# A change to a kernel

A Trainium2 kernel in raw Bass. Each change is traced through the code before it is run; then its result is given, and at the end why.

## The inputs

From the reference program:

~~~python
kernel_name = 'mk_prb_d1_jaxref_r8_4c4b40'
~~~

The reference program's inputs, by name, type and shape:

~~~text
L0_attn_hidden: float32 [1, 2048, 128]
L0_attn_norm1_w: float32 [128]
L0_attn_norm2_w: float32 [128]
L0_attn_g_wq: float32 [128, 128]
L0_attn_g_kv_down: float32 [128, 32]
L0_attn_g_k_up: float32 [32, 32]
L0_attn_g_v_up: float32 [32, 32]
L0_attn_g_wo: float32 [128, 128]
L0_attn_l_wq: float32 [128, 128]
L0_attn_l_wk: float32 [128, 32]
L0_attn_l_wv: float32 [128, 32]
L0_attn_l_wo: float32 [128, 128]
L0_ffn_w_gate: float32 [352, 128]
L0_ffn_w_up: float32 [352, 128]
L0_ffn_w_down: float32 [128, 352]
~~~

## The kernel

This version passes the check below. Parts that the changes do not touch are left out, as marked.

~~~python
from contextlib import ExitStack
import numpy as np
import concourse.bass as bass
from concourse import mybir
ALU = mybir.AluOpType
ACT = mybir.ActivationFunctionType
AX_X = mybir.AxisListType.X
F32 = mybir.dt.float32
F16 = mybir.dt.float16
I32 = mybir.dt.int32
P = 128
S = 2048
D = 128
NH, NKV, HD = 16, 4, 8
GH = NH // NKV
LAT = 32
WIN = 32
FF = 352
CH = 512
NC = S // CH
CT = CH // P
NT = S // P
QC = NH * HD
KC = NKV * HD
SLOT = 4 * HD
QW = P - WIN
NW = CH // QW + 1
LQ = CH - (NW - 1) * QW
QB = 16
RPT = 88
QK_SCALE = 64.0
EXP_SCALE = float(1.0 / (QK_SCALE * QK_SCALE * np.sqrt(np.float32(HD))))
LN_EPS, RMS_EPS = 1e-5, 1e-6
NP_SLOTS = 4
FFN_TILES = [[], [0, 1, 2], [3, 4, 5, 6, 7], [8, 9, 10, 11, 12, 13], [14, 15]]
def window(c, w):
    if w < NW - 1:
        return c * CH + QW * w, QW * w, QW
    return WIN + (c + 1) * CH - P, CH - LQ, LQ
def plan():
    schedule, steps, groups = [], [], []
    state = {"pending": None, "delayed": []}
    def emit(*item):
        schedule.append(item)
    def finish_step(n):
        emit("pv", n)
        if steps[n]["last"]:
            g = steps[n]["group"]
            emit("o_copy", g)
            state["delayed"].append([2, ("o_turn", g)])
    def tick():
        for d in state["delayed"]:
            d[0] -= 1
        while state["delayed"] and state["delayed"][0][0] <= 0:
            emit(*state["delayed"].pop(0)[1])
    def step(kind, c, g, kb, last):
        if kb == 0:
            groups.append((kind, c, g))
        n = len(steps)
        steps.append(dict(kind=kind, c=c, g=g, kb=kb, last=last, group=len(groups) - 1,
                          masked=kind == "local" or kb >= CT * c))
        emit("qk", n)
        if state["pending"] is not None:
            finish_step(state["pending"])
        state["pending"] = n
        tick()
    def flush():
        if state["pending"] is not None:
            finish_step(state["pending"])
        state["pending"] = None
        while state["delayed"]:
            emit(*state["delayed"].pop(0)[1])
    def prep(kind, c):
        return [("norm", kind, c), ("turn_x", kind, c), ("proj", kind, c), ("rope", kind, c)] + [
            ("stack", kind, c, g) for g in range(NKV)]
# ... lines 76 to 88 left out
    def merge(a, b):
        out, j = [], 0
        for i, x in enumerate(a):
            out.append(x)
            while j < len(b) and j * len(a) < (i + 1) * len(b):
                out.append(b[j])
                j += 1
        return out + b[j:]
    def wo(kind, c):
        return [("wo_turn", kind, c), ("wo", kind, c)]
    def ordered(c):
        if c == 0:
            p = prep("global", 1)
            return [p[:3], p[3:4], p[4:], [("ffn_weights",)]]
        tiles = FFN_TILES[c]
        n = len(tiles) // 3
        f = [ffn_run(tiles[:n]), ffn_run(tiles[n:2 * n]), ffn_run(tiles[2 * n:])]
        p, q = prep("local", c - 1), prep("global", c + 1) if c + 1 < NC else []
        return [merge(wo("global", c - 1) + p[:3], f[0]), p[3:], merge(q, f[1]),
                f[2][:len(f[2]) // 2] + wo("local", c - 1) + f[2][len(f[2]) // 2:]]
    for x in [("weights",)] + prep("global", 0):
        emit(*x)
    for c in range(NC):
        fill = ordered(c)
        for g in range(NKV):
            n, f, j = CT * (c + 1), fill[g], 0
            for kb in range(n):
                step("global", c, g, kb, kb == n - 1)
                while kb >= min(3, n - 1) and j < len(f) and (j < (kb - 2) * len(f) / max(1, n - 3) or kb == n - 1):
                    emit(*f[j])
                    j += 1
            if c and g in (1, 2):
# ... lines 121 to 145 left out
JOBS = {"weights": 2, "turn_x": 1, "proj": 2, "stack": 1, "o_turn": 1, "wo_turn": 1, "wo": 1,
        "ffn_weights": 3, "quant_x": 1, "gate_up": 2, "turn_h": 1, "down": 1}
def build(nc, x, norm1_w, norm2_w, g_wq, g_kv_down, g_k_up, g_v_up, g_wo, l_wq, l_wk, l_wv, l_wo,
          w_gate, w_up, w_down, rope_tables, out):
    SCHEDULE, STEPS, GROUPS = plan()
    def n_jobs(item):
        return JOBS.get(item[0], 0) + (item[:2] == ("proj", "local"))
    job_of, jobs = {}, 0
    nth = {}
    seen = {}
    for item in SCHEDULE:
        job_of[item] = jobs
        jobs += n_jobs(item)
        nth[item] = seen.get(item[0], 0)
        seen[item[0]] = nth[item] + 1
    masked_before = [sum(s["masked"] for s in STEPS[:n + 1]) for n in range(len(STEPS))]
    last_step = {s["group"]: n for n, s in enumerate(STEPS) if s["last"]}
    group_at = {g: G for G, g in enumerate(GROUPS)}
    x_v = x.rearrange("a (c t p) d -> c p (a t) d", c=NC, p=P)
    out_v = out.rearrange("a (c t p) d -> c p (a t) d", c=NC, p=P)
    with ExitStack() as ctx:
        def sb(name, shape, dt=F32):
            return ctx.enter_context(nc.sbuf_tensor(name, shape, dt))
        def psum(name, shape, dt=F32):
            return ctx.enter_context(nc.psum_tensor(name, shape, dt))
        def sem(name):
            return ctx.enter_context(nc.semaphore(name))
        scores = psum("scores", [P, GH, CH])
        o_acc = psum("o_acc", [P, 2, CH])
        scratch = psum("scratch", [P, 2, CH])
        x_sb = sb("x_sb", [P, NT, D])
        xn = sb("xn", [P, NT, D])
        x1 = sb("x1", [P, CT, D])
        y = sb("y", [P, 2, CT, D])
        rope_sb = sb("rope_sb", [P, 2, NT, 2 * HD])
        ident = sb("ident", [P, P])
        ident16 = sb("ident16", [P, P], F16)
        wq_raw = {"global": sb("g_wq_raw", [P, QC]), "local": sb("l_wq_raw", [P, QC])}
# ... lines 184 to 187 left out
        nw = {"global": sb("n1w", [P, 1]), "local": sb("n2w", [P, 1])}
        w_qkv = {"global": sb("g_wqkv", [P, QC + 2 * KC]), "local": sb("l_wqkv", [P, QC + 2 * KC])}
        wo_sb = {"global": sb("g_wo_sb", [P, D]), "local": sb("l_wo_sb", [P, D])}
        xr = sb("xr", [P, CT, D])
        xT = {"global": sb("xTg", [P, CH]), "local": sb("xTl", [P, WIN + S])}
        raw = sb("raw", [P, CT, QC + KC])
        rot_a = sb("rot_a", [P, CT, QC + KC])
        rot_b = sb("rot_b", [P, CT, QC + KC])
# ... lines 196 to 203 left out
        ny = sb("ny", [P, CT * (NH + NKV)])
        nt_ = sb("nt_", [P, CT * (NH + NKV)])
        nu = sb("nu", [P, CT * (NH + NKV)])
        QT = {k: [sb(f"QT_{k}{g}", [P, 2 * CH], F16) for g in range(NKV)] for k in ("global", "local")}
        KT = {k: [sb(f"KT_{k}{g}", [P, WIN * (k == "local") + S], F16) for g in range(NKV)]
              for k in ("global", "local")}
        V = {"global": sb("Vg", [P, NT, NKV, 32]), "local": sb("Vl", [P, NC * NW, NKV, 32])}
        probs = sb("probs", [P, NP_SLOTS, GH, CH])
        o_sb = sb("o_sb", [P, 2, CH])
        rden = sb("rden", [P, CT * GH])
        att = {"global": sb("att_g", [P, CT, D]), "local": sb("att_l", [P, CT, D])}
        attT = sb("attT", [P, CH])
        wgu_raw = sb("wgu_raw", [RPT, 2 * FF // RPT, D])
# ... lines 217 to 223 left out
        h2 = sb("h2", [P, FF])
        hq = sb("hq", [P, 2, FF])
        hqT = sb("hqT", [P, 3, P])
        qn = [sb(f"qn{i}", [P, 2 * FF // RPT * D]) for i in range(2)]
        qs = [sb(f"qs{i}", [P, 2 * FF // RPT * D // QB]) for i in range(3)]
        x_loaded = [sem(f"x_loaded{c}") for c in range(NC)]
        attn_w_loaded = sem("attn_w_loaded")
        rope_loaded = sem("rope_loaded")
        ffn_w_loaded = sem("ffn_w_loaded")
        y_stored = sem("y_stored")
# ... lines 234 to 237 left out
        scratch_emptied = sem("scratch_emptied")
# ... lines 239 to 241 left out
        pv_done = sem("pv_done")
        o_copied = sem("o_copied")
        xr_ready = sem("xr_ready")
        tok_ready = sem("tok_ready")
        y_ready = sem("y_ready")
        wq_ready = sem("wq_ready")
        xq_ready = sem("xq_ready")
# ... lines 249 to 252 left out
        def _(sp):
            sp.dma_start(x_sb[:, 0:CT, :], x_v[0]).then_inc(x_loaded[0], 16)
            sp.dma_start(kvd_raw[:], g_kv_down).then_inc(attn_w_loaded, 16)
            sp.dma_start(kvup[:, 0:KC], g_k_up).then_inc(attn_w_loaded, 16)
            sp.dma_start(kvup[:, KC:2 * KC], g_v_up).then_inc(attn_w_loaded, 16)
            sp.dma_start(wq_raw["global"][:], g_wq).then_inc(attn_w_loaded, 16)
            sp.dma_start(nw["global"][:], norm1_w.rearrange("(d a) -> d a", a=1)).then_inc(attn_w_loaded, 16)
            sp.dma_start(nw["local"][:], norm2_w.rearrange("(d a) -> d a", a=1)).then_inc(attn_w_loaded, 16)
            for c in range(1, NC):
                sp.dma_start(x_sb[:, CT * c:CT * (c + 1), :], x_v[c]).then_inc(x_loaded[c], 16)
            nblk = FF // RPT
            sp.dma_start(wgu_raw[:, 0:nblk, :], w_gate.rearrange("(a p) d -> p a d", p=RPT)).then_inc(ffn_w_loaded, 16)
            sp.dma_start(wgu_raw[:, nblk:, :], w_up.rearrange("(a p) d -> p a d", p=RPT)).then_inc(ffn_w_loaded, 16)
            sp.dma_start(wd_raw[:], w_down).then_inc(ffn_w_loaded, 16)
            for c in range(NC):
                sp.wait_ge(y_ready, c + 1)
                sp.dma_start(out_v[c], x_sb[:, CT * c:CT * (c + 1), :]).then_inc(y_stored, 16)
            sp.wait_ge(y_stored, 16 * NC)
        @block.gpsimd
        def _(pool):
            n = [0]
            def order(ins):
                n[0] += 1
                ins.then_inc(pool_done, 1)
                pool.wait_ge(pool_done, n[0])
            order(nc.gpsimd.memset(ident[:], 0.0))
            order(nc.gpsimd.affine_select(out=ident[:], in_=ident[:], compare_op=ALU.not_equal, fill=1.0, base=0,
                                          pattern=[[-1, P]], channel_multiplier=1))
            nc.gpsimd.tensor_copy(ident16[:], ident[:]).then_inc(consts_ready, 1)
            order(nc.gpsimd.memset(V["global"][:], 0.0))
            nc.gpsimd.memset(V["global"][:, :, :, HD:HD + 1], 1.0).then_inc(consts_ready, 1)
            order(nc.gpsimd.memset(V["local"][:], 0.0))
            nc.gpsimd.memset(V["local"][:, :, :, HD:HD + 1], 1.0).then_inc(consts_ready, 1)
            order(nc.gpsimd.memset(xT["local"][:, 0:WIN], 0.0))
            for g in range(NKV):
                last = nc.gpsimd.memset(KT["local"][g][:, 0:WIN], 0.0)
                if g < NKV - 1:
                    order(last)
            last.then_inc(consts_ready, 1)
            def keep(ap, pattern, base, mult, strict=False):
                return nc.gpsimd.affine_select(out=ap, in_=ap, compare_op=ALU.is_gt if strict else ALU.is_ge,
                                               fill=0.0, base=base, pattern=pattern, channel_multiplier=mult)
            for item in SCHEDULE:
                if item[0] != "qk" or not STEPS[item[1]]["masked"]:
                    continue
                s = STEPS[item[1]]
                pr = probs[:, item[1] % NP_SLOTS]
                pool.wait_ge(exp_done, 2 * item[1] + 2)
                if s["kind"] == "global":
                    off = P * (s["kb"] - CT * s["c"])
                    keep(pr[:, :, off:off + P], [[0, GH], [1, P]], 0, -1).then_inc(masked, 1)
                    continue
                body = pr[:, :, 0:QW * (NW - 1)].rearrange("p h (w q) -> p h w q", q=QW)
                tail = pr[:, :, QW * (NW - 1):CH]
                order(keep(body, [[0, GH], [0, NW - 1], [1, QW]], WIN, -1))
                order(keep(body, [[0, GH], [0, NW - 1], [-1, QW]], 0, 1, strict=True))
                if s["c"] == 0:
                    order(keep(pr[:, :, 0:QW], [[0, GH], [0, QW]], -WIN, 1))
                order(keep(tail, [[0, GH], [1, LQ]], P - LQ, -1))
                keep(tail, [[0, GH], [-1, LQ]], WIN - (P - LQ), 1, strict=True).then_inc(masked, 1)
        @block.scalar
        def _(act):
            act.dma_start(rope_sb[:], rope_tables).then_inc(rope_loaded, 16)
            act.dma_start(wq_raw["local"][:], l_wq).then_inc(attn_w_loaded, 16)
            act.dma_start(wkv_raw[:, 0:KC], l_wk).then_inc(attn_w_loaded, 16)
            act.dma_start(wkv_raw[:, KC:2 * KC], l_wv).then_inc(attn_w_loaded, 16)
            act.dma_start(wo_sb["global"][:], g_wo).then_inc(attn_w_loaded, 16)
            act.dma_start(wo_sb["local"][:], l_wo).then_inc(attn_w_loaded, 16)
            for item in SCHEDULE:
                if item[0] == "qk":
                    n = item[1]
                    s = STEPS[n]
                    off = max(0, P * (s["kb"] - CT * s["c"])) if s["kind"] == "global" else 0
                    for pair in range(2):
                        act.wait_ge(scores_ready, 2 * n + pair + 1)
                        if n >= NP_SLOTS and pair == 0:
                            act.wait_ge(pv_done, n - NP_SLOTS + 1)
                        nc.scalar.activation(probs[:, n % NP_SLOTS, 2 * pair:2 * pair + 2, off:CH],
                                             scores[:, 2 * pair:2 * pair + 2, off:CH],
                                             ACT.Exp, scale=EXP_SCALE).then_inc(exp_done, 1)
                elif item[0] == "gate_up":
                    t, j = nth[item], job_of[item]
                    act.wait_ge(scratch_ready, j + 1)
                    nc.scalar.activation(e_gate[:, t % 2, :], scratch[:, j % 2, 0:FF], ACT.Exp,
                                         scale=-1.0).then_inc(gate_exp, 1)
        @block.tensor
        def _(pe):
            def claim(j):
                if j >= 2:
                    pe.wait_ge(scratch_emptied, j - 1)
                return scratch[:, j % 2, :]
            def emptied(item):
                pe.wait_ge(scratch_emptied, job_of[item] + n_jobs(item))
            pe.wait_ge(consts_ready, 1)
            for item in SCHEDULE:
# ... lines 348 to 355 left out
                elif kind == "turn_x":
                    b = claim(j)
                    pe.wait_ge(xr_ready, nth[item] + 1)
                    for t in range(CT):
                        mm = nc.tensor.transpose(b[:, P * t:P * (t + 1)], xr[:, t, :], ident[:])
                    mm.then_inc(scratch_ready, 1)
                elif kind == "proj":
                    _, k, c = item
                    emptied(("weights",))
                    emptied(("turn_x", k, c))
                    xTc = xT[k][:] if k == "global" else xT[k][:, WIN + CH * c:WIN + CH * (c + 1)]
                    width = QC + 2 * KC if k == "global" else QC + KC
                    for half in range(2):
                        b = claim(j + half)
                        for i in range(2):
                            t = 2 * half + i
                            mm = nc.tensor.matmul(b[:, width * i:width * (i + 1)], xTc[:, P * t:P * (t + 1)],
                                                  w_qkv[k][:, 0:width], start=True, stop=True)
                        mm.then_inc(scratch_ready, 1)
                    if k == "local":
                        if c == 0:
                            pe.wait_ge(consts_ready, 4)
                        b = claim(j + 2)
                        for w in range(NW):
                            k0 = window(c, w)[0]
                            mm = nc.tensor.matmul(b[:, KC * w:KC * (w + 1)], xT[k][:, k0:k0 + P],
                                                  w_qkv[k][:, QC + KC:QC + 2 * KC], start=True, stop=True)
                        mm.then_inc(scratch_ready, 1)
                elif kind == "stack":
                    _, k, c, g = item
                    b = claim(j).bitcast(F16)
                    pe.wait_ge(tok_ready, nth[item] // NKV + 1)
                    for t in range(CT):
                        nc.tensor.transpose(b[:, P * t:P * (t + 1)],
                                            q_stack[:, t * NH + GH * g:t * NH + GH * (g + 1), :], ident16[:])
                    for t in range(CT):
                        mm = nc.tensor.transpose(b[:, CH + P * t:CH + P * (t + 1)],
                                                 k_rep[:, t * NKV + g, :, :], ident16[:])
                    mm.then_inc(scratch_ready, 1)
                elif kind == "qk":
                    n = item[1]
                    s = STEPS[n]
                    k, c, g, kb = s["kind"], s["c"], s["g"], s["kb"]
                    emptied(("stack", k, c, g))
                    for pair in range(2):
                        if n >= 1:
                            pe.wait_ge(exp_done, 2 * n - 1 + pair)
                        if k == "global":
                            off = max(0, P * (kb - CT * c))
                            for i in (2 * pair, 2 * pair + 1):
                                rows = slice(SLOT * i, SLOT * (i + 1))
                                mm = nc.tensor.matmul(scores[:, i, off:CH], KT[k][g][rows, P * kb:P * (kb + 1)],
                                                      QT[k][g][rows, CH * (c % 2) + off:CH * (c % 2 + 1)], start=True, stop=True)
                        else:
                            for w in range(NW):
                                k0, q0, nq = window(c, w)
                                for i in (2 * pair, 2 * pair + 1):
                                    rows = slice(SLOT * i, SLOT * (i + 1))
                                    mm = nc.tensor.matmul(scores[:, i, q0:q0 + nq], KT[k][g][rows, k0:k0 + P],
                                                          QT[k][g][rows, CH * (c % 2) + q0:CH * (c % 2) + q0 + nq],
                                                          start=True, stop=True)
                        mm.then_inc(scores_ready, 1)
                elif kind == "pv":
                    n = item[1]
                    s = STEPS[n]
                    k, c, g, kb, G = s["kind"], s["c"], s["g"], s["kb"], s["group"]
                    if kb == 0 and G >= 2:
                        pe.wait_ge(o_copied, G - 1)
                    if s["masked"]:
                        pe.wait_ge(masked, masked_before[n])
                    else:
                        pe.wait_ge(exp_done, 2 * n + 2)
# ... lines 428 to 434 left out
                                                  skip_group_check=True)
                    else:
                        for w in range(NW):
                            _, q0, nq = window(c, w)
                            for i in range(GH):
                                mm = nc.tensor.matmul(o_acc[32 * i:32 * i + 32, G % 2, q0:q0 + nq],
                                                      V[k][:, NW * c + w, g, :], pr[:, i, q0:q0 + nq],
                                                      start=True, stop=True)
                    mm.then_inc(pv_done, 1)
                elif kind == "o_turn":
                    G = item[1]
                    b = claim(j)
                    pe.wait_ge(o_copied, G + 1)
                    for t in range(CT):
                        mm = nc.tensor.transpose(b[:, P * t:P * (t + 1)], o_sb[:, G % 2, P * t:P * (t + 1)], ident[:])
                    mm.then_inc(scratch_ready, 1)
                elif kind == "wo_turn":
                    _, k, c = item
# ... lines 453 to 457 left out
                elif kind == "wo":
# ... lines 459 to 461 left out
                    for t in range(CT):
                        mm = nc.tensor.matmul(b[:, P * t:P * (t + 1)], attT[:, P * t:P * (t + 1)], wo_sb[k][:],
                                              start=True, stop=True)
                    mm.then_inc(scratch_ready, 1)
                elif kind == "ffn_weights":
                    nblk = FF // RPT
                    pe.wait_ge(wq_ready, 1)
                    for m in range(2):
                        b = claim(j + m)
                        for a in range(nblk):
                            mm = nc.tensor.transpose(b[:, RPT * a:RPT * (a + 1)], wgu_raw[:, nblk * m + a, :],
                                                     ident[0:RPT, 0:RPT])
                        mm.then_inc(scratch_ready, 1)
                    b = claim(j + 2)
                    pe.wait_ge(wq_ready, 2)
                    for a in range(3):
                        m = min(P, FF - P * a)
                        mm = nc.tensor.transpose(b[0:m, P * a:P * (a + 1)], wd_raw[:, P * a:P * a + m], ident[:])
                    mm.then_inc(scratch_ready, 1)
                elif kind == "quant_x":
                    b = claim(j)
                    pe.wait_ge(xq_ready, nth[item] + 1)
                    for t in range(CT):
                        mm = nc.tensor.transpose(b[:, P * t:P * (t + 1)], xq[:, t, :], ident[:])
                    mm.then_inc(scratch_ready, 1)
                elif kind == "gate_up":
                    t = item[1]
# ... lines 489 to 509 left out
        def _(dve):
            count = [0]
            def order(ins):
                count[0] += 1
                ins.then_inc(dve_done, 1)
                dve.wait_ge(dve_done, count[0])
            v = nc.vector
            def rsqrt(n):
                a, b, t, u = nx[:, 0:n], ny[:, 0:n], nt_[:, 0:n], nu[:, 0:n]
                order(v.tensor_scalar(t.bitcast(I32), a.bitcast(I32), 1, None, ALU.logical_shift_right))
                order(v.tensor_scalar(b.bitcast(I32), t.bitcast(I32), -1.0, float(0x5F3759DF), ALU.mult, ALU.add))
                for _ in range(3):
                    order(v.tensor_tensor(t, b, b, ALU.mult))
                    order(v.scalar_tensor_tensor(u, t, -0.5, a, ALU.mult, ALU.mult))
                    order(v.scalar_tensor_tensor(b, u, 1.5, b, ALU.add, ALU.mult))
            def fp4(dst, src, parts, n):
                nb = n // QB
                amax, sc, ri = (q[0:parts, 0:nb] for q in qs)
                a, c = qn[0][0:parts, 0:n], qn[1][0:parts, 0:n]
                def blocks(ap):
                    return ap.rearrange("p (b k) -> p b k", k=QB)
                def wide(ap):
                    return ap.rearrange("p (b k) -> p b k", k=1).to_broadcast([parts, nb, QB])
                order(v.tensor_reduce(amax, blocks(src), AX_X, ALU.max, apply_absolute_value=True))
                order(v.tensor_scalar(sc, amax, 1.0 / 6.0, 1e-12, ALU.mult, ALU.max))
                order(v.reciprocal(ri, sc))
                order(v.tensor_scalar(ri, ri, 1.0 - 2.0 ** -24, None, ALU.mult))
                order(v.tensor_tensor(blocks(a), blocks(src), wide(ri), ALU.mult))
                order(v.tensor_scalar(c.bitcast(I32), a.bitcast(I32), 0x7F800000, None, ALU.bitwise_and))
                order(v.tensor_scalar(c, c, 1.0, 1.5 * 2.0 ** 22, ALU.max, ALU.mult))
                order(v.tensor_tensor(a, a, c, ALU.add))
                order(v.tensor_tensor(a, a, c, ALU.subtract))
                return v.tensor_tensor(blocks(dst), blocks(a), wide(sc), ALU.mult)
            def job(j):
                dve.wait_ge(scratch_ready, j + 1)
                return scratch[:, j % 2, :]
            def heads(ap):
                return ap.rearrange("p (h i two) -> p h two i", two=2, i=HD // 2)
            def paired(ap):
                return ap.rearrange("p (h two i) -> p h two i", two=2, i=HD // 2)
            def along(ap, n):
                return ap.rearrange("p (t a) -> p t a", a=1).to_broadcast([P, ap.shape[1], n])
            for item in SCHEDULE:
# ... lines 553 to 561 left out
                    v.tensor_scalar(paired(g_w[:, 0:QC]), heads(wq_raw["global"][:]), n1, None, ALU.mult)
                    v.tensor_scalar(paired(l_w[:, 0:QC]), heads(wq_raw["local"][:]), n2, None, ALU.mult)
# ... lines 564 to 592 left out
                    v.tensor_tensor(xr[:], src, along(ny[:, 0:CT], D), ALU.mult).then_inc(xr_ready, 1)
                elif kind == "turn_x":
                    _, k, c = item
                    xTc = xT[k][:] if k == "global" else xT[k][:, WIN + CH * c:WIN + CH * (c + 1)]
                    b = job(j)
                    v.tensor_copy(xTc, b).then_inc(scratch_emptied, 1)
                elif kind == "proj":
                    _, k, c = item
                    width = QC + 2 * KC if k == "global" else QC + KC
                    for half in range(2):
                        b = job(j + half)[:, 0:2 * width].rearrange("p (t n) -> p t n", n=width)
                        last = v.tensor_copy(raw[:, 2 * half:2 * half + 2, :], b[:, :, 0:QC + KC])
                        if k == "global":
                            if c == 0 and half == 0:
                                dve.wait_ge(consts_ready, 2)
                            for i in range(2):
                                last = v.tensor_copy(V[k][:, CT * c + 2 * half + i, :, 0:HD],
                                                     b[:, i, QC + KC:].rearrange("p (g d) -> p g d", d=HD))
                        last.then_inc(scratch_emptied, 1)
                    if k == "local":
                        if c == 0:
                            dve.wait_ge(consts_ready, 3)
                        b = job(j + 2)[:, 0:NW * KC].rearrange("p (w d) -> p w d", d=HD)
                        v.tensor_copy(V[k][:, NW * c:NW * (c + 1)].rearrange("p w g d -> p (w g) d")[:, :, 0:HD],
                                      b).then_inc(scratch_emptied, 1)
                    dve.wait_ge(scratch_emptied, j + n_jobs(item))
                elif kind == "rope":
                    _, k, c = item
                    if k == "global" and c == 0:
                        dve.wait_ge(rope_loaded, 16)
                    nhk, half = NH + NKV, HD // 2
                    raw_h = raw[:].rearrange("p t (h d) -> p (t h) d", d=HD)
# ... lines 625 to 635 left out
                        def all_heads(lo, hi):
                            return table[:, t:t + 1, lo:hi].to_broadcast([P, nhk, hi - lo])
# ... lines 638 to 659 left out
                    v.tensor_copy(k_rep[:], k_stack[:].rearrange("p (n a) s -> p n a s", a=1).to_broadcast(
                        [P, CT * NKV, GH, SLOT])).then_inc(tok_ready, 1)
                elif kind == "stack":
                    _, k, c, g = item
                    pad = WIN * (k == "local")
                    b = job(j).bitcast(F16)
                    v.tensor_copy(QT[k][g][:, CH * (c % 2):CH * (c % 2 + 1)], b[:, 0:CH])
                    v.tensor_copy(KT[k][g][:, pad + CH * c:pad + CH * (c + 1)],
                                  b[:, CH:2 * CH]).then_inc(scratch_emptied, 1)
                elif kind == "o_copy":
                    G = item[1]
                    dve.wait_ge(pv_done, last_step[G] + 1)
                    v.tensor_copy(o_sb[:, G % 2, :], o_acc[:, G % 2, :]).then_inc(o_copied, 1)
                elif kind == "o_turn":
# ... lines 674 to 676 left out
                    for t in range(CT):
                        last = v.tensor_tensor(
                            att[k][:, t, GH * HD * g:GH * HD * (g + 1)].rearrange("p (h d) -> p h d", d=HD),
                            b[:, GH * t:GH * (t + 1), 0:HD], along(rden[:, GH * t:GH * (t + 1)], HD), ALU.mult)
                    last.then_inc(scratch_emptied, 1)
                elif kind == "wo_turn":
                    v.tensor_copy(attT[:], job(j)).then_inc(scratch_emptied, 1)
                elif kind == "wo":
                    _, k, c = item
                    b = job(j).rearrange("p (t d) -> p t d", d=D)
                    if k == "global":
                        v.tensor_tensor(x1[:], xn[:, CT * c:CT * (c + 1), :], b, ALU.add).then_inc(scratch_emptied, 1)
                        dve.wait_ge(scratch_emptied, j + 1)
                    else:
                        v.tensor_tensor(y[:, c % 2], x1[:], b, ALU.add).then_inc(scratch_emptied, 1)
                        dve.wait_ge(scratch_emptied, j + 1)
                elif kind == "final":
                    c = item[1]
                    v.tensor_tensor(x_sb[:, CT * c:CT * (c + 1), :], y[:, c % 2], x_sb[:, CT * c:CT * (c + 1), :],
                                    ALU.add).then_inc(y_ready, 1)
                elif kind == "ffn_weights":
                    dve.wait_ge(ffn_w_loaded, 48)
                    flat = wgu_raw[:].rearrange("p a d -> p (a d)")
                    fp4(flat, flat, RPT, 2 * FF // RPT * D).then_inc(wq_ready, 1)
                    dve.wait_ge(wq_ready, 1)
                    fp4(wd_raw[:], wd_raw[:], P, FF).then_inc(wq_ready, 1)
                    for m in range(2):
                        v.tensor_copy(wguT[:, FF * m:FF * (m + 1)], job(j + m)[:, 0:FF]).then_inc(scratch_emptied, 1)
                    b = job(j + 2).rearrange("p (a d) -> p a d", d=D)
                    tail = FF - 2 * P
                    v.tensor_copy(wdT[:, 0:2, :], b[:, 0:2, :])
                    v.tensor_copy(wdT[0:tail, 2, :], b[0:tail, 2, :]).then_inc(scratch_emptied, 1)
                elif kind == "quant_x":
                    c = item[1]
# ... lines 711 to 736 left out
INS = ["L0_attn_hidden", "L0_attn_norm1_w", "L0_attn_norm2_w", "L0_attn_g_wq", "L0_attn_g_kv_down",
       "L0_attn_g_k_up", "L0_attn_g_v_up", "L0_attn_g_wo", "L0_attn_l_wq", "L0_attn_l_wk", "L0_attn_l_wv",
       "L0_attn_l_wo", "L0_ffn_w_gate", "L0_ffn_w_up", "L0_ffn_w_down"]
def rope_constants():
    tables = np.zeros((P, 2, NT, 2 * HD), np.float32)
    for b, base in enumerate((1000000.0, 10000.0)):
        inv = (np.float32(1.0) / np.float32(base) ** (np.arange(0, HD, 2, dtype=np.float32) / np.float32(HD)))
        angle = np.arange(S, dtype=np.float32)[:, None] * inv.astype(np.float32)[None, :]
        cos, sin = np.cos(angle), np.sin(angle)
        rows = np.concatenate([cos, cos, -sin, sin], axis=1)
        tables[:, b] = rows.reshape(NT, P, 2 * HD).transpose(1, 0, 2)
    return tables
def kernel(**inputs):
    import concourse.bacc as bacc
    from concourse.bass_utils import run_bass_kernel_spmd
    nc = bacc.Bacc("TRN2", target_bir_lowering=False, num_devices=1)
    arrays = {f"in_{n}": np.ascontiguousarray(inputs[n]) for n in INS}
    arrays["rope_tables"] = rope_constants()
    args = [nc.dram_tensor(n, a.shape, mybir.dt.from_np(a.dtype), kind="ExternalInput").ap()
            for n, a in arrays.items()]
    out = nc.dram_tensor("out", (1, S, D), F32, kind="ExternalOutput").ap()
    build(nc, *args, out)
    r = run_bass_kernel_spmd(nc, [arrays], core_ids=[0])
    return r.results[0]["out"]
~~~

## The check

Each version is built for the chip and then run in the instruction-level simulator with its race detector on. The run must end, and the outputs must be finite and agree with the reference within bounds. A version can fail by a data race, a semaphore race, a deadlock, NaN or inf, wrong values, a read of memory that it has not written, or a refusal by the build. The simulator fills memory that was never written with NaN and refuses most reads of bytes that still belong to an earlier tile. The race detector takes semaphore waits and drains, with what follows from them, as order. Queue order serves between TensorE's matmuls and transposes, except in the row-tile case below; on another engine it does not order a compute instruction's write after an earlier compute instruction's read, whatever the distance. It also counts as data races, when nothing orders them, two engines on one PSUM bank and 32-partition quadrant, reads included; two matmuls from different row tiles of one tiling mode into one bank and quadrant; and two Pool instructions in which different Q7 cores both read or both write the same 16 partitions, the cores being counted from each operand's start partition. A wait on an engine's compute instruction covers its earlier compute instructions. Most reads of SBUF or PSUM bytes last written under another tensor's name are refused, padding included.

## Change 1, to the kernel above

~~~diff
--- before.py
+++ after.py
@@ -32,14 +32,15 @@
 EXP_SCALE = float(1.0 / (QK_SCALE * QK_SCALE * np.sqrt(np.float32(HD))))
 LN_EPS, RMS_EPS = 1e-5, 1e-6
 NP_SLOTS = 4
+PV_LAG = 2
 FFN_TILES = [[], [0, 1, 2], [3, 4, 5, 6, 7], [8, 9, 10, 11, 12, 13], [14, 15]]
-def window(c, w):
+def window(w):
     if w < NW - 1:
-        return c * CH + QW * w, QW * w, QW
-    return WIN + (c + 1) * CH - P, CH - LQ, LQ
+        return QW * w, QW * w, QW
+    return WIN + CH - P, CH - LQ, LQ
 def plan():
     schedule, steps, groups = [], [], []
-    state = {"pending": None, "delayed": []}
+    state = {"pending": [], "delayed": []}
     def emit(*item):
         schedule.append(item)
     def finish_step(n):
@@ -60,14 +61,13 @@
         steps.append(dict(kind=kind, c=c, g=g, kb=kb, last=last, group=len(groups) - 1,
                           masked=kind == "local" or kb >= CT * c))
         emit("qk", n)
-        if state["pending"] is not None:
-            finish_step(state["pending"])
-        state["pending"] = n
+        state["pending"].append(n)
+        if len(state["pending"]) > PV_LAG:
+            finish_step(state["pending"].pop(0))
         tick()
     def flush():
-        if state["pending"] is not None:
-            finish_step(state["pending"])
-        state["pending"] = None
+        while state["pending"]:
+            finish_step(state["pending"].pop(0))
         while state["delayed"]:
             emit(*state["delayed"].pop(0)[1])
     def prep(kind, c):
@@ -114,7 +114,8 @@
             n, f, j = CT * (c + 1), fill[g], 0
             for kb in range(n):
                 step("global", c, g, kb, kb == n - 1)
-                while kb >= min(3, n - 1) and j < len(f) and (j < (kb - 2) * len(f) / max(1, n - 3) or kb == n - 1):
+                lead = min(PV_LAG + 2, n - 1)
+                while kb >= lead and j < len(f) and (j < (kb - lead + 1) * len(f) / max(1, n - lead) or kb == n - 1):
                     emit(*f[j])
                     j += 1
             if c and g in (1, 2):
@@ -159,6 +160,7 @@
         nth[item] = seen.get(item[0], 0)
         seen[item[0]] = nth[item] + 1
     masked_before = [sum(s["masked"] for s in STEPS[:n + 1]) for n in range(len(STEPS))]
+    PREPS = [item[1:3] for item in SCHEDULE if item[0] == "norm"]
     last_step = {s["group"]: n for n, s in enumerate(STEPS) if s["last"]}
     group_at = {g: G for G, g in enumerate(GROUPS)}
     x_v = x.rearrange("a (c t p) d -> c p (a t) d", c=NC, p=P)
@@ -176,7 +178,7 @@
         x_sb = sb("x_sb", [P, NT, D])
         xn = sb("xn", [P, NT, D])
         x1 = sb("x1", [P, CT, D])
-        y = sb("y", [P, 2, CT, D])
+        y = sb("y", [P, CT, D])
         rope_sb = sb("rope_sb", [P, 2, NT, 2 * HD])
         ident = sb("ident", [P, P])
         ident16 = sb("ident16", [P, P], F16)
@@ -189,7 +191,7 @@
         w_qkv = {"global": sb("g_wqkv", [P, QC + 2 * KC]), "local": sb("l_wqkv", [P, QC + 2 * KC])}
         wo_sb = {"global": sb("g_wo_sb", [P, D]), "local": sb("l_wo_sb", [P, D])}
         xr = sb("xr", [P, CT, D])
-        xT = {"global": sb("xTg", [P, CH]), "local": sb("xTl", [P, WIN + S])}
+        xT = {"global": sb("xTg", [P, CH]), "local": sb("xTl", [P, WIN + CH])}
         raw = sb("raw", [P, CT, QC + KC])
         rot_a = sb("rot_a", [P, CT, QC + KC])
         rot_b = sb("rot_b", [P, CT, QC + KC])
@@ -204,10 +206,12 @@
         ny = sb("ny", [P, CT * (NH + NKV)])
         nt_ = sb("nt_", [P, CT * (NH + NKV)])
         nu = sb("nu", [P, CT * (NH + NKV)])
-        QT = {k: [sb(f"QT_{k}{g}", [P, 2 * CH], F16) for g in range(NKV)] for k in ("global", "local")}
-        KT = {k: [sb(f"KT_{k}{g}", [P, WIN * (k == "local") + S], F16) for g in range(NKV)]
+        halves = {"global": 2, "local": 1}
+        q_T = [sb(f"q_T{g}", [P, CH], F16) for g in range(NKV)]
+        q_pad = {k: sb(f"q_pad_{k}", [P, halves[k], NH, CH], F16) for k in ("global", "local")}
+        KT = {k: [sb(f"KT_{k}{g}", [P, S if k == "global" else WIN + CH], F16) for g in range(NKV)]
               for k in ("global", "local")}
-        V = {"global": sb("Vg", [P, NT, NKV, 32]), "local": sb("Vl", [P, NC * NW, NKV, 32])}
+        V = {"global": sb("Vg", [P, NT, NKV, 32]), "local": sb("Vl", [P, NW, NKV, 32])}
         probs = sb("probs", [P, NP_SLOTS, GH, CH])
         o_sb = sb("o_sb", [P, 2, CH])
         rden = sb("rden", [P, CT * GH])
@@ -224,8 +228,8 @@
         h2 = sb("h2", [P, FF])
         hq = sb("hq", [P, 2, FF])
         hqT = sb("hqT", [P, 3, P])
-        qn = [sb(f"qn{i}", [P, 2 * FF // RPT * D]) for i in range(2)]
-        qs = [sb(f"qs{i}", [P, 2 * FF // RPT * D // QB]) for i in range(3)]
+        qn = [sb(f"qn{i}", [P, CT * D]) for i in range(2)]
+        qs = [sb(f"qs{i}", [P, CT * D // QB]) for i in range(3)]
         x_loaded = [sem(f"x_loaded{c}") for c in range(NC)]
         attn_w_loaded = sem("attn_w_loaded")
         rope_loaded = sem("rope_loaded")
@@ -242,6 +246,8 @@
         pv_done = sem("pv_done")
         o_copied = sem("o_copied")
         xr_ready = sem("xr_ready")
+        q_spread = {k: [sem(f"q_spread_{k}{g}") for g in range(NKV)] for k in ("global", "local")}
+        pads_zero = sem("pads_zero")
         tok_ready = sem("tok_ready")
         y_ready = sem("y_ready")
         wq_ready = sem("wq_ready")
@@ -264,9 +270,23 @@
             sp.dma_start(wgu_raw[:, 0:nblk, :], w_gate.rearrange("(a p) d -> p a d", p=RPT)).then_inc(ffn_w_loaded, 16)
             sp.dma_start(wgu_raw[:, nblk:, :], w_up.rearrange("(a p) d -> p a d", p=RPT)).then_inc(ffn_w_loaded, 16)
             sp.dma_start(wd_raw[:], w_down).then_inc(ffn_w_loaded, 16)
-            for c in range(NC):
-                sp.wait_ge(y_ready, c + 1)
-                sp.dma_start(out_v[c], x_sb[:, CT * c:CT * (c + 1), :]).then_inc(y_stored, 16)
+            zeroed = 0
+            for item in SCHEDULE:
+                if item[0] == "stack":
+                    _, k, c, g = item
+                    need = 3 if k == "local" else min(c, 1) + 1
+                    if need > zeroed:
+                        sp.wait_ge(pads_zero, need)
+                        zeroed = need
+                    sp.wait_ge(scratch_emptied, job_of[item] + 1)
+                    for i in range(GH):
+                        rows = slice(SLOT * i, SLOT * (i + 1))
+                        sp.dma_start(q_pad[k][rows, c % halves[k], GH * g + i, :], q_T[g][rows, :]).then_inc(
+                            q_spread[k][g], 16)
+                elif item[0] == "final":
+                    c = item[1]
+                    sp.wait_ge(y_ready, c + 1)
+                    sp.dma_start(out_v[c], x_sb[:, CT * c:CT * (c + 1), :]).then_inc(y_stored, 16)
             sp.wait_ge(y_stored, 16 * NC)
         @block.gpsimd
         def _(pool):
@@ -279,6 +299,7 @@
             order(nc.gpsimd.affine_select(out=ident[:], in_=ident[:], compare_op=ALU.not_equal, fill=1.0, base=0,
                                           pattern=[[-1, P]], channel_multiplier=1))
             nc.gpsimd.tensor_copy(ident16[:], ident[:]).then_inc(consts_ready, 1)
+            nc.gpsimd.memset(q_pad["global"][:, 0].bitcast(I32), 0).then_inc(pads_zero, 1)
             order(nc.gpsimd.memset(V["global"][:], 0.0))
             nc.gpsimd.memset(V["global"][:, :, :, HD:HD + 1], 1.0).then_inc(consts_ready, 1)
             order(nc.gpsimd.memset(V["local"][:], 0.0))
@@ -289,6 +310,8 @@
                 if g < NKV - 1:
                     order(last)
             last.then_inc(consts_ready, 1)
+            nc.gpsimd.memset(q_pad["global"][:, 1].bitcast(I32), 0).then_inc(pads_zero, 1)
+            nc.gpsimd.memset(q_pad["local"][:].bitcast(I32), 0).then_inc(pads_zero, 1)
             def keep(ap, pattern, base, mult, strict=False):
                 return nc.gpsimd.affine_select(out=ap, in_=ap, compare_op=ALU.is_gt if strict else ALU.is_ge,
                                                fill=0.0, base=base, pattern=pattern, channel_multiplier=mult)
@@ -363,7 +386,7 @@
                     _, k, c = item
                     emptied(("weights",))
                     emptied(("turn_x", k, c))
-                    xTc = xT[k][:] if k == "global" else xT[k][:, WIN + CH * c:WIN + CH * (c + 1)]
+                    xTc = xT[k][:] if k == "global" else xT[k][:, WIN:WIN + CH]
                     width = QC + 2 * KC if k == "global" else QC + KC
                     for half in range(2):
                         b = claim(j + half)
@@ -377,7 +400,7 @@
                             pe.wait_ge(consts_ready, 4)
                         b = claim(j + 2)
                         for w in range(NW):
-                            k0 = window(c, w)[0]
+                            k0 = window(w)[0]
                             mm = nc.tensor.matmul(b[:, KC * w:KC * (w + 1)], xT[k][:, k0:k0 + P],
                                                   w_qkv[k][:, QC + KC:QC + 2 * KC], start=True, stop=True)
                         mm.then_inc(scratch_ready, 1)
@@ -397,23 +420,22 @@
                     s = STEPS[n]
                     k, c, g, kb = s["kind"], s["c"], s["g"], s["kb"]
                     emptied(("stack", k, c, g))
+                    pe.wait_ge(q_spread[k][g], 16 * GH * (c + 1))
+                    q = q_pad[k][:, c % halves[k]]
                     for pair in range(2):
                         if n >= 1:
                             pe.wait_ge(exp_done, 2 * n - 1 + pair)
                         if k == "global":
                             off = max(0, P * (kb - CT * c))
                             for i in (2 * pair, 2 * pair + 1):
-                                rows = slice(SLOT * i, SLOT * (i + 1))
-                                mm = nc.tensor.matmul(scores[:, i, off:CH], KT[k][g][rows, P * kb:P * (kb + 1)],
-                                                      QT[k][g][rows, CH * (c % 2) + off:CH * (c % 2 + 1)], start=True, stop=True)
+                                mm = nc.tensor.matmul(scores[:, i, off:CH], KT[k][g][:, P * kb:P * (kb + 1)],
+                                                      q[:, GH * g + i, off:CH], start=True, stop=True)
                         else:
                             for w in range(NW):
-                                k0, q0, nq = window(c, w)
+                                k0, q0, nq = window(w)
                                 for i in (2 * pair, 2 * pair + 1):
-                                    rows = slice(SLOT * i, SLOT * (i + 1))
-                                    mm = nc.tensor.matmul(scores[:, i, q0:q0 + nq], KT[k][g][rows, k0:k0 + P],
-                                                          QT[k][g][rows, CH * (c % 2) + q0:CH * (c % 2) + q0 + nq],
-                                                          start=True, stop=True)
+                                    mm = nc.tensor.matmul(scores[:, i, q0:q0 + nq], KT[k][g][:, k0:k0 + P],
+                                                          q[:, GH * g + i, q0:q0 + nq], start=True, stop=True)
                         mm.then_inc(scores_ready, 1)
                 elif kind == "pv":
                     n = item[1]
@@ -435,10 +457,10 @@
                                                   skip_group_check=True)
                     else:
                         for w in range(NW):
-                            _, q0, nq = window(c, w)
+                            _, q0, nq = window(w)
                             for i in range(GH):
                                 mm = nc.tensor.matmul(o_acc[32 * i:32 * i + 32, G % 2, q0:q0 + nq],
-                                                      V[k][:, NW * c + w, g, :], pr[:, i, q0:q0 + nq],
+                                                      V[k][:, w, g, :], pr[:, i, q0:q0 + nq],
                                                       start=True, stop=True)
                     mm.then_inc(pv_done, 1)
                 elif kind == "o_turn":
@@ -465,15 +487,15 @@
                     mm.then_inc(scratch_ready, 1)
                 elif kind == "ffn_weights":
                     nblk = FF // RPT
-                    pe.wait_ge(wq_ready, 1)
                     for m in range(2):
                         b = claim(j + m)
+                        pe.wait_ge(wq_ready, m + 1)
                         for a in range(nblk):
                             mm = nc.tensor.transpose(b[:, RPT * a:RPT * (a + 1)], wgu_raw[:, nblk * m + a, :],
                                                      ident[0:RPT, 0:RPT])
                         mm.then_inc(scratch_ready, 1)
                     b = claim(j + 2)
-                    pe.wait_ge(wq_ready, 2)
+                    pe.wait_ge(wq_ready, 3)
                     for a in range(3):
                         m = min(P, FF - P * a)
                         mm = nc.tensor.transpose(b[0:m, P * a:P * (a + 1)], wd_raw[:, P * a:P * a + m], ident[:])
@@ -593,8 +615,10 @@
                     v.tensor_tensor(xr[:], src, along(ny[:, 0:CT], D), ALU.mult).then_inc(xr_ready, 1)
                 elif kind == "turn_x":
                     _, k, c = item
-                    xTc = xT[k][:] if k == "global" else xT[k][:, WIN + CH * c:WIN + CH * (c + 1)]
+                    xTc = xT[k][:] if k == "global" else xT[k][:, WIN:WIN + CH]
                     b = job(j)
+                    if k == "local" and c:
+                        order(v.tensor_copy(xT[k][:, 0:WIN], xT[k][:, CH:CH + WIN]))
                     v.tensor_copy(xTc, b).then_inc(scratch_emptied, 1)
                 elif kind == "proj":
                     _, k, c = item
@@ -613,7 +637,7 @@
                         if c == 0:
                             dve.wait_ge(consts_ready, 3)
                         b = job(j + 2)[:, 0:NW * KC].rearrange("p (w d) -> p w d", d=HD)
-                        v.tensor_copy(V[k][:, NW * c:NW * (c + 1)].rearrange("p w g d -> p (w g) d")[:, :, 0:HD],
+                        v.tensor_copy(V[k][:].rearrange("p w g d -> p (w g) d")[:, :, 0:HD],
                                       b).then_inc(scratch_emptied, 1)
                     dve.wait_ge(scratch_emptied, j + n_jobs(item))
                 elif kind == "rope":
@@ -661,10 +685,16 @@
                         [P, CT * NKV, GH, SLOT])).then_inc(tok_ready, 1)
                 elif kind == "stack":
                     _, k, c, g = item
-                    pad = WIN * (k == "local")
                     b = job(j).bitcast(F16)
-                    v.tensor_copy(QT[k][g][:, CH * (c % 2):CH * (c % 2 + 1)], b[:, 0:CH])
-                    v.tensor_copy(KT[k][g][:, pad + CH * c:pad + CH * (c + 1)],
+                    k_at = CH * c if k == "global" else WIN
+                    if k == "local" and c:
+                        order(v.tensor_copy(KT[k][g][:, 0:WIN], KT[k][g][:, CH:CH + WIN]))
+                    p_of = nth[item] // NKV
+                    if p_of:
+                        k_b, c_b = PREPS[p_of - 1]
+                        dve.wait_ge(q_spread[k_b][g], 16 * GH * (c_b + 1))
+                    v.tensor_copy(q_T[g][:], b[:, 0:CH])
+                    v.tensor_copy(KT[k][g][:, k_at:k_at + CH],
                                   b[:, CH:2 * CH]).then_inc(scratch_emptied, 1)
                 elif kind == "o_copy":
                     G = item[1]
@@ -688,17 +718,19 @@
                         v.tensor_tensor(x1[:], xn[:, CT * c:CT * (c + 1), :], b, ALU.add).then_inc(scratch_emptied, 1)
                         dve.wait_ge(scratch_emptied, j + 1)
                     else:
-                        v.tensor_tensor(y[:, c % 2], x1[:], b, ALU.add).then_inc(scratch_emptied, 1)
+                        v.tensor_tensor(y[:], x1[:], b, ALU.add).then_inc(scratch_emptied, 1)
                         dve.wait_ge(scratch_emptied, j + 1)
                 elif kind == "final":
                     c = item[1]
-                    v.tensor_tensor(x_sb[:, CT * c:CT * (c + 1), :], y[:, c % 2], x_sb[:, CT * c:CT * (c + 1), :],
+                    v.tensor_tensor(x_sb[:, CT * c:CT * (c + 1), :], y[:], x_sb[:, CT * c:CT * (c + 1), :],
                                     ALU.add).then_inc(y_ready, 1)
                 elif kind == "ffn_weights":
                     dve.wait_ge(ffn_w_loaded, 48)
-                    flat = wgu_raw[:].rearrange("p a d -> p (a d)")
-                    fp4(flat, flat, RPT, 2 * FF // RPT * D).then_inc(wq_ready, 1)
-                    dve.wait_ge(wq_ready, 1)
+                    nblk = FF // RPT
+                    for m in range(2):
+                        flat = wgu_raw[:, nblk * m:nblk * (m + 1), :].rearrange("p a d -> p (a d)")
+                        fp4(flat, flat, RPT, nblk * D).then_inc(wq_ready, 1)
+                        dve.wait_ge(wq_ready, m + 1)
                     fp4(wd_raw[:], wd_raw[:], P, FF).then_inc(wq_ready, 1)
                     for m in range(2):
                         v.tensor_copy(wguT[:, FF * m:FF * (m + 1)], job(j + m)[:, 0:FF]).then_inc(scratch_emptied, 1)
~~~

### Trace

1. The diff, hunk by hunk.
- `PV_LAG = 2`; `window(w)` is relative to one chunk; `pending` becomes a list; `step` and `flush` pop from it; the fill `lead` changes; `PREPS` is added.
- `y` loses its second half. `xT["local"]`, `KT["local"]` and `V["local"]` shrink to one chunk. `QT` is replaced by `q_T` and `q_pad`. `qn` and `qs` are halved.
- New semaphores: `q_spread[k][g]`, `pads_zero`. SP spreads `q_T` rows into `q_pad`; Pool zeroes `q_pad`.
- PE qk contracts over 128 rows; proj and pv use the one-chunk buffers; `ffn_weights` waits become 1, 2, 3.
- DVE carries 32 columns in `turn_x` and `stack`, waits on `q_spread`, and splits the fp4 of `wgu_raw`.
- Not altered: `finish_step`, `tick`, and the two slots of `o_sb` and `o_acc`.

2. Space. Added: `q_pad` 32768 + 16384 and `q_T` 4096, together 53248 bytes per partition. Removed: `QT` 16384, local `KT` 12288, local `V` 18·4·32·4 = 9216, `xT` 6144, `y` 2048, `qn` 4096, `qs` 384, together 50560. Growth is 2688 bytes. The total has unprinted declarations, so it is not formed.

3. Is `q_pad` written before it is read? Pool zeroes all 128 partitions of each part, and each memset increments `pads_zero` in the order global half 0, global half 1, local. SP waits 1, 2 or 3 to match. Its DMA fills rows 32i..32i+31 of plane `GH*g+i`. PE waits `q_spread[k][g]` at 64·(c+1), which is four DMAs of 16. The DMA page warns that an intermediate count proves nothing when DMAs share a semaphore; here the full count is awaited. Could a later chunk's DMAs fill an earlier count? DVE waits for the preceding prep's full `q_spread` before rewriting `q_T[g]`, so the chain global 0, global 1, local 0, … keeps one chunk's DMAs of a given semaphore in flight. This closes.

4. Are `q_T` and `q_pad` rewritten too early? For `q_T`, `dve.wait_ge(q_spread[k_b][g], 16 * GH * (c_b + 1))` closes it. For `q_pad`, SP waits `scratch_emptied` at the stack job. DVE gave that after `scratch_ready` from the PE stack transpose, which follows the earlier chunk's qk on PE. Global halves alternate, and local preps of chunk c+1 come in the next outer trip. The order carries through.

5. Full-row qk. `k_rep` repeats the 32-row slot four times, and `q_pad` is zero outside slot i, so the 128-row product equals the old 32-row product. fp16 operands are kept, and each head still has its own scores bank. Legal.

6. One-chunk local buffers. `xT` is 544 columns; the copy of 512..543 into 0..31 follows `job(j)`, hence PE's earlier proj reads, and `order(...)` places it before the overwrite of 32..543. KT likewise. The last window starts at 32+512−128 = 416 and ends at 544, in bounds. Local `V` for chunk c is written after `job(j+2)`; pv of chunk c−1 precedes that proj, since fill begins at kb ≥ 4 and the lag is two steps.

7. fp4 sizes: nblk = 4, 4·128 = 512 = `CT*D`; 352 fits; `qs` needs 32. PE waits 1, 2, 3 for the two halves and `wd_raw`, and DVE waits each half before reusing `qn`. Closed. Uses of `y` by `final` depend on its place in the schedule, which is not printed.

8. Lag against `probs`: exp n waits `pv_done` ≥ n−3, that is pv n−4. At step n−1 the schedule has already emitted pv n−3. No cycle.

9. Lag against `o_sb` in the steady state. At step s, pv(s−2) is followed by `o_copy(G)` and an entry of 2, which `tick` makes 1; the next step emits pv and `o_copy(G+1)`, then `o_turn(G)`. `o_copy(G+2)`, which reuses slot `G % 2`, comes one step later and waits `pv_done`, which PE gives after `o_turn(G)`. Safe.

10. Lag against `o_sb` in `flush`. Suspicion: can two groups be finished there while a third's turn is still delayed? Local groups have one step each, so two pending steps are two groups. Take four local steps L0..L3 after an empty pending list. L2 emits pv0, `o_copy` 0, delay 1. L3 emits pv1, `o_copy` 1, then `tick` emits `o_turn` 0 and leaves `o_turn` 1 at delay 1. `flush` runs its whole pending loop first: pv2, `o_copy` 2, pv3, `o_copy` 3. Only then come `o_turn` 1, 2, 3.

11. `o_copy` 3 writes the same half of `o_sb` as `o_copy` 1, before `o_turn` 1 reads it. On DVE, `dve.wait_ge(pv_done, last_step[G] + 1)` covers pv3, but `o_turn` 1 follows pv3 on PE, so that wait does not protect the read. On PE, `pe.wait_ge(o_copied, G + 1)` for group 1 is met by `o_copy` 1. `claim(j)` waits for job j−2, and job j−1 is already `o_turn` 0, so nothing there waits for `o_copy` 3. The read and the write are unordered; if the copy lands first, group 1's output is lost too. With the old lag, `flush` finished only one step, and `o_turn` of G−2 had already been emitted.

12. Does the schedule end this way? The tail of `plan` is not printed. The last local chunk needs `wo("global", 3)`, so its four groups come after all global steps, and `wo("local", 3)` needs their turns, which is what `flush` provides. The race needs at least three single-step groups before a flush. A flush between the second and the third of the four local steps would avoid it.

13. Weighing. The other new accesses close: `q_pad` by the full `q_spread` count, the one-chunk buffers by `job(j)`, the fp4 halves by `wq_ready`. The one fault is in `flush`: PE's read of `o_sb` in `o_turn` against DVE's write in `o_copy` two groups later. The detector should meet this unordered pair before any output comparison. The unprinted tail is the remaining doubt. The forecast is a data race.

Verdict before the run: it fails with a data race (chance of passing: 10 in 100).

### Result

The version failed with a data race.

~~~text
RaceCondition: Single-core race (core 0)
WRITE(o_sb) without proper synchronization with prior op READ(o_sb) which is PE instruction #2722, but this WRITE is only synchronized with PE instructions through #2721.
Prior Instruction I-5601 :  PE Matmult wait:S[o_copied]>=30 out=[dt.float32@scratch_set:[[1024, 128], [1, 128]]] in=[dt.float32@ident_set:[[128, 128], [1, 128]], dt.float32@o_sb_set+512:[[1024, 128], [1, 128]]] start_tensor_calc=True stop_tensor_calc=True is_transpose=True tile_size=(128, 128) tile_position=(0, 0) 
Current Instruction I-7969 : DVE TensorCopy wait:S[pv_done]>=176 out=[dt.float32@o_sb_set+512:[[1024, 128], [1, 512]]] in=[dt.float32@o_acc_set+512:[[1024, 128], [1, 512]]]  update:S[o_copied]++1
~~~

## Trying a fix

Steps 10 and 11 found this. `o_copied>=30` marks `o_turn` 29 on PE, #2722; `pv_done>=176` marks `o_copy` 31 on DVE. Both use `o_sb` half 1. The wait covers only #2721. `flush` must emit the due turn between its two pending steps, before the last pv.

~~~diff
--- before.py
+++ after.py
@@ -69,4 +69,5 @@
         while state["pending"]:
             finish_step(state["pending"].pop(0))
+            tick()
         while state["delayed"]:
             emit(*state["delayed"].pop(0)[1])
~~~

After the last pending steps but one, `tick` now emits `o_turn` 29 before pv 175, so the `pv_done` wait of `o_copy` 31 covers the read. All engines follow the same `SCHEDULE`, and job numbers are recomputed, so no count or space changes. `PV_LAG` stays 2. The risk is a fault behind this one: the last output projection and the single `y`, whose `final` places are not printed. The stop came late in the run, which makes a pass likely. Chance of passing: 86 in 100.

The patched version passed the check.

The pass confirms that `tick()` in `flush` cures the fault: pv 175 now follows `o_turn` 29 on PE. It was not run on a chip. `PV_LAG` stays 2, and nothing of the change is given up. The cause's "must emit the due turn" "before the last pv" is too strong: emitting it after that pv but before `o_copy` 31 would likely also do, since DVE's `o_turn` would wait on its scratch job (a left-out line).

## Why change 1 failed

Rule, from the check: a write must be ordered after another engine's earlier read by semaphore waits or drains, or by what follows from them. Before the change the `pv_done` wait of `o_copy` covered the read, because `o_turn` of two groups earlier stood ahead of that pv in PE's queue. DVE's part of that `o_turn` also stood ahead of `o_copy`, and its wait on the scratch job (a left-out line) likely covered the read too. In the failing `flush` both parts of `o_turn` 29 came after `o_copy` 31, so neither wait served.

A chip would be at risk too: the Trainium skill's architecture page calls the engines independent and unsynchronised access to the same memory a real hazard. `o_turn` 29 could read group 31's data (not run).

The trace in hindsight. Steps 10 and 11 decided it. Step 12 is false in "needs at least three single-step groups before a flush": two suffice, G-1 and G, if group G-2 of any length ends in the step just before them. Step 12 also inferred the unprinted tail; the message confirms only its end, where two one-step groups are drained together. Steps 4 and 6 rest partly on unprinted places of the local steps, and step 11's "job j−1 is already `o_turn` 0" on no other job coming between. The byte sums of step 2 (53248, 50560, 2688) recount correctly. The patched version's pass leaves no `y` fault, step 7's open doubt, visible to the check.

To carry over. When a software-pipelining lag grows, run the final drain by hand with the shortest groups: check that each delayed reader of a two-slot buffer is still emitted before the writer two groups later, and that a wait ahead of the writer covers it.
